# A change to a kernel

A Trainium2 kernel in raw Bass. Each change is traced through the code before it is run; then its result is given, and at the end why.

## The inputs

The reference program's inputs, by name, type and shape:

~~~text
x: float32 [625, 768]
src: int32 [10000]
dst: int32 [10000]
edge_type_4: int32 [10000]
L0_gnn_W1: float32 [4, 768, 768]
L0_gnn_root1: float32 [768, 768]
L0_gnn_b1: float32 [768]
L0_gnn_W2: float32 [4, 768, 768]
L0_gnn_root2: float32 [768, 768]
L0_gnn_b2: float32 [768]
L0_gnn_W3: float32 [4, 768, 768]
L0_gnn_root3: float32 [768, 768]
L0_gnn_b3: float32 [768]
L1_gnn_W1: float32 [768, 768]
L1_gnn_b1: float32 [768]
L1_gnn_W2: float32 [768, 768]
L1_gnn_b2: float32 [768]
L2_gnn_W1: float32 [768, 1024]
L2_gnn_a_src1: float32 [4, 256]
L2_gnn_a_dst1: float32 [4, 256]
L2_gnn_b1: float32 [1024]
L2_gnn_g1: float32 [1024]
L2_gnn_be1: float32 [1024]
L2_gnn_Wr1: float32 [768, 1024]
L2_gnn_br1: float32 [1024]
L2_gnn_W2: float32 [1024, 768]
L2_gnn_a_src2: float32 [1, 768]
L2_gnn_a_dst2: float32 [1, 768]
L2_gnn_b2: float32 [768]
L2_gnn_g2: float32 [768]
L2_gnn_be2: float32 [768]
L2_gnn_Wr2: float32 [1024, 768]
L2_gnn_br2: float32 [768]
L3_gnn_W1: float32 [768, 768]
L3_gnn_a_src1: float32 [8, 96]
L3_gnn_a_dst1: float32 [8, 96]
L3_gnn_b1: float32 [768]
L3_gnn_W2: float32 [768, 768]
L3_gnn_a_src2: float32 [1, 768]
L3_gnn_a_dst2: float32 [1, 768]
L3_gnn_b2: float32 [768]
~~~

## The kernel

This version passes the check below. Parts that the changes do not touch are left out, as marked.

~~~python
from contextlib import ExitStack
import concourse.bass as bass
from concourse import mybir
F32 = mybir.dt.float32
F32R = mybir.dt.float32r
BF16 = mybir.dt.bfloat16
FP16 = mybir.dt.float16
I32 = mybir.dt.int32
I16 = mybir.dt.int16
ALU = mybir.AluOpType
ACT = mybir.ActivationFunctionType
AX = mybir.AxisListType
N = 625
D = 768
E = 10000
BP = 125
NB = N // BP
KC = D // 128
HW = 384
# ... lines 20 to 35 stand in the diff
WRING = 10
OH_RING = 10
RAW = 5
# ... lines 39 to 46 left out
NC = N + 1
BX = BP + 2
EXACT = 4096
# ... lines 50 to 54 left out
WPITCH = HW + 2 * HEADS3
# ... lines 56 to 130 left out
LAYERS = (Q0, Q1, Q2, Q3)
# ... lines 132 to 140 left out
    for at in halves:
# ... lines 142 to 148 left out
class Memory:
    def __init__(self, nc):
        base = (nc.sbuf_base + 63) // 64 * 64
        def at(name, shape, dt, offset):
            return nc.alloc_sbuf_tensor_at(name, shape, dt, offset=base + offset)
# ... lines 154 to 156 left out
        wh = 1536
        wl = wh + WRING * WPITCH * 4
        raw = wl + WRING * WPITCH * 4
        x = raw + RAW * HW * 4
        xn = x + 30144
        ah = xn + D * NB * 4
        al = ah + 50112
        ci = al + 50176
        h = ci + 6272
        bias = h + 6208
        tail = bias + 9216
# ... lines 168 to 170 left out
        self.wh, self.wl = self.wh_pads[:, :, 0:HW], self.wl_pads[:, :, 0:HW]
        self.raw = at("w_raw", [128, RAW, HW], F32, raw)
# ... lines 173 to 175 left out
        self.cnt = at("edge_counts", [128, NREL, NB, NC], I16, ah)
        self.cnt_lo = at("edge_counts_lo", [128, 2, NB, NC], F32R, ah + 25056)
        self.adj = [at(f"adjacency{r}", [128, NB, NC], F32R, al + (NREL - 1 - r) * 12544)
                    for r in range(NREL)]
        self.ctot = at("counts_all", [128, NB, N], I16, ci)
        self.hh = at("h_hi", [128, 2, HX], F32R, h)
        self.hl = at("h_lo", [128, 2, HX], F32R, h + 3104)
        self.bias0 = at("rgcn_bias", [128, RLAYERS, D], F32, bias)
        self.packed = at("packed_sums", [128, NB, NC], F32, ah + 25056)
# ... lines 185 to 198 stand in the diff
        self.src_f = edge("src_f", [128, ET], F32, 960)
# ... lines 200 to 219 stand in the diff
        self.tile_h = edge("tile_h", [128, ET], FP16, 8672)
        self.local_f = edge("local_f", [128, ET], F32, 8832)
# ... lines 222 to 228 stand in the diff
        self.degs = at("degrees", [128, NREL, NB], F32, tail)
        self.inv = at("inv_degrees", [128, NREL, NB], F32, tail + 96)
        self.node = at("node_numbers", [128, 2, NB], F32, tail + 192)
        self.flag = at("row_flags", [128, 2, NB], F32, tail + 256)
# ... lines 233 to 243 left out
        self.xres = at("x_residual", [128, NB, D], F32, ah)
        self.ch = at("gcn_counts_hi", [128, NB, NC], F32R, ah + 15360)
# ... lines 246 to 251 stand in the diff
        self.resid = at("residual_product", [128, NB, HID], F32, ah + 35936)
        self.tiles = at("score_tiles", [128, 12, N], F32, ah + 56416)
# ... lines 254 to 265 left out
        self.al = at("al", [128, NB, 2 * HEADS3], F32, ah + 99008)
# ... lines 267 to 292 left out
def program(nc, x, src, dst, etype, weights, rgcn_bias, gcn_bias, vec, out):
    ctx = ExitStack()
    with ctx:
        nc.disable_value_cache = True
        mem = Memory(nc)
        ps = ctx.enter_context(nc.psum_tensor("psum", [128, 8 * 512], F32))
        def sem(name):
            return ctx.enter_context(nc.semaphore(name))
        consts_ready = sem("consts_ready")
# ... lines 302 to 306 left out
        blocks_known = sem("blocks_known")
        columns_counted = sem("columns_counted")
        columns_ready = sem("columns_ready")
        ranked = sem("ranked")
# ... lines 311 to 314 left out
        sizes_ready = sem("sizes_ready")
        iota_ready = sem("iota_ready")
        place_steps = sem("place_steps")
        place_ready = sem("place_ready")
# ... lines 319 to 321 left out
        sweep_read = sem("sweep_read")
        snapped = sem("snapped")
        odd_ready = sem("odd_ready")
        decoded = sem("decoded")
        ctot_begun = sem("ctot_begun")
        early_root = sem("early_root")
        early_read = sem("early_read")
        adj_ready = sem("adj_ready")
# ... lines 330 to 332 left out
        counts_lo_ready = sem("counts_lo_ready")
# ... lines 334 to 340 left out
        w_hi_ready = sem("w_hi_ready")
        w_lo_ready = sem("w_lo_ready")
# ... lines 343 to 371 left out
        OUT_L = 2 * H_UNITS
# ... lines 373 to 379 stand in the diff
        def bank(b, a=0, e=512, p=BP):
            return ps[0:p, b * 512 + a:b * 512 + e]
# ... lines 382 to 397 left out
        def turn_bank(q, banks):
# ... lines 399 to 406 stand in the diff
                out += [("fill", b), ("perms", b)]
                if 0 <= b - 2 < NB:
# ... lines 409 to 415 stand in the diff
                    if (s, t) in WEIGHTS_AFTER:
                        out.append(("weights",) + WEIGHTS_AFTER[s, t])
                    if t in ROOTS_AFTER[s]:
                        out.append(("root",) + roots.pop(0))
                    if s and t >= 14 and t % 5 == 4 and (t - 14) // 5 < NB:
                        out.append(("odd", s - 1, (t - 14) // 5))
# ... lines 422 to 428 stand in the diff
        gemm_done = sem("gemm_done")
# ... lines 430 to 593 left out
        def _(pool):
            nc.gpsimd.iota(mem.iota[:, :], pattern=[[1, N + 1]], base=0, channel_multiplier=0,
                           allow_small_or_imprecise_dtypes=True)
            nc.gpsimd.memset(mem.ident[:, :], 0.0)
            nc.gpsimd.memset(mem.ones_b[:, :], 1.0)
            nc.gpsimd.memset(mem.before[:, :], 1.0).then_inc(consts_ready, 1)
            pool.wait_ge(consts_ready, 1)
            nc.gpsimd.affine_select(out=mem.ident[:, :], in_=mem.ident[:, :], compare_op=ALU.not_equal, fill=1.0,
                                    base=0, pattern=[[-1, 128]], channel_multiplier=1)
            nc.gpsimd.affine_select(out=mem.before[:, :], in_=mem.before[:, :], compare_op=ALU.is_gt, fill=0.0,
                                    base=0, pattern=[[1, BP]], channel_multiplier=-1).then_inc(consts_ready, 1)
            nc.gpsimd.iota(mem.iota_w[:, :, :], pattern=[[1, 128], [0, BATCH]], base=0, channel_multiplier=0,
                           allow_small_or_imprecise_dtypes=True).then_inc(iota_ready, 1)
            nc.gpsimd.memset(mem.ones[:, :], 1.0)
            nc.gpsimd.iota(mem.node[:, 0, :], pattern=[[BP, NB]], base=1, channel_multiplier=1,
                           allow_small_or_imprecise_dtypes=True)
            nc.gpsimd.iota(mem.node[:, 1, :], pattern=[[-BP, NB]], base=N, channel_multiplier=-1,
# ... lines 611 to 617 stand in the diff
            nc.gpsimd.memset(mem.dinv[:, :], 0.0)
            nc.gpsimd.memset(mem.oh_dst[:, :, N:NC], 1.0).then_inc(consts_ready, 1)
            placed = [0]
            def place_step(ins):
                placed[0] += 1
# ... lines 623 to 645 stand in the diff
                pool.sem_inc(pool_turn, 1)
                nc.gpsimd.tensor_copy(mem.wh[:, slot, :], mem.raw[:, raw_slot, :]).then_inc(w_hi_ready, 1)
                pool.wait_ge(w_hi_ready, c + 1)
                nc.gpsimd.tensor_tensor(mem.wl[:, slot, :], mem.raw[:, raw_slot, :],
                                        mem.wh[:, slot, :].bitcast(F32), ALU.subtract).then_inc(w_lo_ready, 1)
# ... lines 651 to 654 left out
            def split_lo(c0, c1):
                for c in range(c0, c1):
                    pool.wait_ge(w_hi_ready, c + 1)
                    nc.gpsimd.tensor_tensor(mem.wl[:, c % WRING, :], mem.raw[:, c % RAW, :],
                                            mem.wh[:, c % WRING, :].bitcast(F32), ALU.subtract).then_inc(w_lo_ready, 1)
            pool.wait_ge(w_lo_ready, 2 * WRING)
# ... lines 661 to 747 left out
        def _(act):
# ... lines 749 to 754 left out
            act.wait_ge(consts_ready, 1)
# ... lines 756 to 783 stand in the diff
                nc.scalar.activation(mem.xn[0:BP, m, f * HW:(f + 1) * HW], bank(7, 0, HW), ACT.Copy
                                     ).then_inc(early_read, 1)
            def h_hi(i, m, u, scale=None):
                act.wait_ge(h_done, i + 1)
                p, slot = span(m), i % 2
                if scale is None:
                    nc.scalar.activation(mem.hh[0:p, slot, 0:HW], bank(ring_bank(u), 0, HW, p), ACT.Copy
                                         ).then_inc(h_hi_ready, 1)
                else:
                    nc.scalar.activation(mem.hh[0:p, slot, 0:HW], bank(ring_bank(u), 0, HW, p), ACT.Copy,
                                         scale=scale[0:p, m:m + 1]).then_inc(h_hi_ready, 1)
            def first_split(a, e):
                for c in range(a, e):
                    act.wait_ge(raw_loaded[c % RAW], 16 * (c // RAW + 1))
                    if c >= WRING:
                        act.wait_ge(w_used, c - WRING + 1)
                    nc.scalar.activation(mem.wh[:, c % WRING, :], mem.raw[:, c % RAW, :], ACT.Copy
                                         ).then_inc(w_hi_ready, 1)
            FIRST_SPLITS = {(0, 4): (10, 15), (1, 0): (15, 16), (1, 4): (16, 2 * WRING)}
            last_sweep = None
            for step in plan:
                if step[0] == "turn":
                    turn_hi(0, KC, mem.xh, ACT.Copy, step[1])
                    if step[1] in (2, 4):
# ... lines 808 to 840 stand in the diff
            pre_order = list(PRE_SLOTS)
            def load_chunk(c):
# ... lines 843 to 845 left out
                if k == 0:
# ... lines 847 to 850 left out
                    for side in range(2):
                        act.dma_start(mem.pre_rows[:, n % 2, side, 0:width],
                                      vec[A_ROWS[i][side]][a:a + width].rearrange("(a n) -> a n", a=1)
                                      .to_broadcast([128, width])).then_inc(pre_rows_loaded[n % 2], 16)
# ... lines 855 to 1144 left out
        def _(dve):
            steps = [0]
            def link(ins):
                steps[0] += 1
                ins.then_inc(vchain, 1)
                dve.wait_ge(vchain, steps[0])
# ... lines 1151 to 1160 left out
                    ins.then_inc(xT_lo_ready, 1)
            dve.wait_ge(edges_loaded, 48)
# ... lines 1163 to 1204 stand in the diff
                r = b % 2
                if b >= 2:
                    dve.wait_ge(perm_used, b - 1)
                same = mem.same[0:BP, r, :, :]
                nc.vector.tensor_tensor(same, mem.iota_w[0:BP, 0:BLOCK_TILES, :], over_width(mem.tile_h, b, BLOCK_TILES),
                                        ALU.is_equal).then_inc(same_ready, 1)
# ... lines 1211 to 1217 left out
            def sorted_edges():
                dve.wait_ge(sorted_done, 1)
# ... lines 1220 to 1252 stand in the diff
                                            mem.wh[:, c % WRING, :].bitcast(F32), ALU.subtract).then_inc(w_lo_ready, 1)
            dve.wait_ge(iota_ready, 1)
            for step in plan:
                if step[0] == "fill":
# ... lines 1257 to 1271 stand in the diff
                q, slot = span(m), i % 2
                o, p, h = mem.hl[0:q, slot, 0:HW], bank(ring_bank(u), 0, HW, q), mem.hh[0:q, slot, 0:HW].bitcast(F32)
                if scale is None:
                    nc.vector.tensor_tensor(o, p, h, ALU.subtract).then_inc(h_lo_ready, 1)
# ... lines 1276 to 1285 stand in the diff
            dve.wait_ge(sweep_done, SWEEPS)
# ... lines 1287 to 1292 stand in the diff
                    for j in range(2):
                        nc.vector.tensor_copy(t[:, :, N + j:N + j + 1], t[:, :, bass.ds(chosen[j], 1)].bitcast(F32)
# ... lines 1295 to 1316 left out
            def inverse_degrees(r):
                dve.wait_ge(out_done, (r + 1) * NB)
                raw = ps[0:BP, 0:NB * 512].rearrange("p (m n) -> p m n", m=NB)[:, :, HW]
# ... lines 1320 to 1328 left out
                dve.wait_ge(gsqrt_ready, 1)
                nc.vector.reciprocal(mem.dinv[0:BP, :], mem.deg[0:BP, :]).then_inc(dinv_ready, 1)
# ... lines 1331 to 1343 stand in the diff
                nc.vector.scalar_tensor_tensor(v, v.bitcast(F32), mem.keep[96:BX, :], ps[96:BX, 7 * 512:7 * 512 + e - a],
                                               ALU.mult, ALU.add).then_inc(over_read, 1)
# ... lines 1346 to 1455 left out
            def scores_split(i):
                q = LAYERS[i]
                w, first = 2 * q.heads, q.chunk % WRING
# ... lines 1459 to 1468 left out
            def beside(l, f, i):
# ... lines 1470 to 1472 left out
                if l == 0 and f == 0:
# ... lines 1474 to 1480 stand in the diff
                            counts_lo(0, m)
# ... lines 1482 to 1872 left out
        def _(pe):
# ... lines 1874 to 1900 left out
            def aggregate(counts, s, slot, i, after_gemm, free=None, width=HW):
                pe.wait_ge(h_lo_ready, i + 1)
                p = span(s)
                for m in range(NB):
# ... lines 1905 to 1910 left out
                    ins = nc.tensor.matmul(o, a, mem.hh[0:p, slot, 0:width], start=False, stop=(s == NB - 1),
                                           skip_group_check=True)
# ... lines 1913 to 1919 left out
            def agg1(layer, f, s, after_gemm):
# ... lines 1921 to 1924 left out
                if layer == 0 and s == NB - 1:
                    pe.wait_ge(over_read, 2 * NREL + 3)
                aggregate(mem.ch, s, i % 2, i, after_gemm, OUT_L1 + (layer * 2 + f - 1) * NB)
# ... lines 1928 to 1944 stand in the diff
                    ins = nc.tensor.matmul(bank(0, 0, 2 * BLOCK_TILES, 128), mem.perm[0:BP, b % 2, :, c],
                                           mem.goal[0:BP, b % 2, :, :, c].rearrange("p k w -> p (k w)"),
                                           start=(b + c == 0), stop=(b == BATCHES - 1 and c == BATCH - 1),
                                           skip_group_check=True)
                ins.then_inc(sorted_done if b == BATCHES - 1 else perm_used, 1)
            def early(f, m):
                pe.wait_ge(early_read, f * NB + m)
                gemm_block(bank(7, 0, HW), mem.xh, mem.xl, m, KC, f * KC, f * KC, HW, True, owed=(f == 1 and m == 0)
# ... lines 1953 to 1959 stand in the diff
                    if s:
                        pe.wait_ge(sweep_read, (s - 1) * READS + i + 1)
# ... lines 1962 to 1983 stand in the diff
            for step in plan:
# ... lines 1985 to 1996 left out
            pe.wait_ge(sweep_read, SWEEPS * READS)
# ... lines 1998 to 2499 left out
~~~

## The check

Each version is built for the chip and then run in the instruction-level simulator with its race detector on. The run must end, and the outputs must be finite and agree with the reference within bounds. A version can fail by a data race, a semaphore race, a deadlock, NaN or inf, wrong values, a read of memory that it has not written, or a refusal by the build. The simulator fills memory that was never written with NaN and refuses most reads of bytes that still belong to an earlier tile.

## Change 1, to the kernel above

~~~diff
--- before.py
+++ after.py
@@ -20,16 +20,18 @@
 NREL = 4
 RLAYERS = 3
 ET = E // BP
-BLOCK_TILES = 84
+PAIRS = 2
+BUCKETS = PAIRS * NB
+BLOCK_TILES = 88
 GROUP = BLOCK_TILES // 2
 FIELD = GROUP * 128
-BASE = 5632
+BASE = 5664
 MIDDLE = FIELD // 2
 SNAP = 1.5 * 2 ** 23
 BATCH = 8
 BATCHES = ET // BATCH
 DIGITS = 7
-WORDS = BLOCK_TILES // DIGITS
+GROUP_WORDS = -(-GROUP // DIGITS)
 HID = 1024
 HEADS2, C2 = 4, 256
 HEADS3, C3 = 8, 96
@@ -185,14 +187,14 @@
         self.snapped = at("packed_snapped", [128, 2, NC], F32, ah + 37600)
         self.perm = at("slot_onehot", [128, 2, 128, BATCH], FP16, ah + 25056)
         self.goal = at("tile_onehot", [128, 2, 2, BLOCK_TILES, BATCH], FP16, ah + 29152)
-        self.same = at("same_tile", [128, 2, BLOCK_TILES, BATCH], FP16, ah + 34528)
+        self.same = at("same_tile", [128, 2, BLOCK_TILES, BATCH], FP16, ah + 34784)
         self.iota_w = at("iota_wide", [128, 128, BATCH], FP16, ah + 37600)
-        self.odd = at("odd_counts", [128, 2, NC], I16, ah + 42624)
+        self.odd = at("odd_counts", [128, NB, NC], I16, ci)
         self.even = at("even_counts", [128, 2, NC], I16, ah + 45152)
         self.init_cols = at("init_columns", [128, 512], BF16, ah + 47680)
-        self.oh_src = at("onehot_src", [128, GROUP, BP + 1], BF16, al)
-        self.oh_dst = at("onehot_dst", [128, OH_RING, NC], BF16, al + 10592)
-        self.iota = at("iota", [128, N + 1], FP16, al + 23136)
+        self.oh_src = at("onehot_src", [128, BLOCK_TILES, BP + 1], BF16, al)
+        self.oh_dst = at("onehot_dst", [128, OH_RING, NC], BF16, al + 22176)
+        self.iota = at("iota", [128, N + 1], FP16, al + 34720)
         def edge(name, shape, dt, offset):
             return at(name, shape, dt, ci + offset)
         self.edges_i = edge("edges_int", [128, 3, ET], I32, 0)
@@ -200,20 +202,25 @@
         self.dst_f = edge("dst_f", [128, ET], F32, 1280)
         self.typ_f = edge("typ_f", [128, ET], F32, 1600)
         self.code_f = edge("code_f", [128, ET], F32, 1920)
-        self.beyond = edge("beyond_block", [128, NB - 1, ET], F32, 2240)
-        self.inside = edge("inside_block", [128, NB, ET], BF16, 3520)
-        self.ranks = edge("ranks", [128, NB, ET], F32, 4320)
+        self.beyond = at("beyond_bucket", [128, BUCKETS - 1, ET], F32, al + 40000)
+        self.inside = at("inside_bucket", [128, BUCKETS, ET], BF16, al + 42880)
+        self.ranks = at("ranks", [128, BUCKETS, ET], F32, al + 44480)
+        self.place = edge("tile_block", [128, PAIRS * GROUP_WORDS, DIGITS], F32, 2240)
+        self.later = edge("bucket_after", [128, PAIRS * GROUP_WORDS * DIGITS], F32, 2656)
+        self.word_f = edge("word_f", [128, 3 * GROUP_WORDS], F32, 3072)
+        self.word_i = edge("tile_words", [128, 3 * GROUP_WORDS + 1], I32, 3168)
+        self.tile_no = edge("tile_numbers", [128, PAIRS, GROUP_WORDS * DIGITS], F32, 3264)
+        self.lower = edge("lower_buckets", [128, BUCKETS, BUCKETS], F32, 3680)
+        self.sizes = edge("lower_sizes", [128, BUCKETS, BUCKETS], F32, 4096)
+        self.first = edge("bucket_first_slot", [128, BUCKETS], F32, 4512)
+        self.size_i = edge("bucket_tiles_int", [128, 2, BUCKETS], I32, 4576)
+        self.size_f = edge("bucket_tiles", [128, BUCKETS], F32, 4672)
+        self.order_f = edge("order_key", [128, ET], F32, 4736)
+        self.first_pair = edge("dst_of_second_pair", [128, GROUP], F32, 5056)
         self.rank_i = edge("rank_int", [128, 3, ET], I32, 5920)
         self.high_f = edge("high_f", [128, ET], F32, 6880)
         self.tile_f = edge("tile_f", [128, ET], F32, 7200)
-        self.col_sums = edge("column_sums", [128, NB], BF16, 7520)
-        self.size_i = edge("block_tiles_int", [128, 2, NB], I32, 7552)
-        self.size_f = edge("block_tiles", [128, NB], F32, 7616)
-        self.first = edge("block_first_tile", [128, NB], F32, 7648)
-        self.place = edge("tile_block", [128, WORDS, DIGITS], F32, 7680)
-        self.later = edge("block_after", [128, BLOCK_TILES], F32, 9216)
-        self.word_f = edge("word_f", [128, WORDS], F32, 8032)
-        self.word_i = edge("tile_words", [128, WORDS], I32, 8096)
+        self.col_sums = edge("column_sums", [128, BUCKETS], BF16, 7520)
         self.key_h = edge("key_h", [128, ET], FP16, 8192)
         self.code_h = edge("code_h", [128, ET], FP16, 8352)
         self.slot_h = edge("slot_h", [128, ET], FP16, 8512)
@@ -222,7 +229,7 @@
         self.s_odd = edge("sorted_odd", [128, BLOCK_TILES], F32, 9760)
         self.s_src = edge("sorted_src", [128, BLOCK_TILES], F32, 10112)
         self.s_val = edge("sorted_value", [128, BLOCK_TILES], F32, 10464)
-        self.dst_pair = edge("dst_of_pair", [128, 2, BLOCK_TILES], F32, 11520)
+        self.dst_pair = edge("dst_of_sweep", [128, 3, GROUP], F32, 11520)
         self.before = at("strictly_before", [128, BP], BF16, tail + 3072)
         self.init_rows = at("init_rows", [128, BP], BF16, tail + 3328)
         self.ones_b = at("ones_bf16", [128, 2], BF16, tail + 3584)
@@ -246,6 +253,9 @@
         self.cl = at("gcn_counts_lo", [128, NB, NC], F32R, ah + 27904)
         self.cf = at("gcn_counts", [128, NB, NC], F32, ah + 27904)
         self.row_sum = at("row_sums", [128, NB], F32, tail + 3616)
+        self.offset = at("count_offset", [128, PAIRS], F32, tail + 3648)
+        self.swap = at("first_pair_longer", [128, 1], F32, tail + 3680)
+        self.added_i = at("added_relation", [128, 1], I32, tail + 3712)
         self.bias1 = at("gcn_bias", [128, 2, D], F32, bias)
         self.diag = at("mask_diagonal", [128, BP], F32, ah + 68928)
         self.feat = at("features", [128, 1028 * NB], F32, ah + 15360)
@@ -373,7 +383,7 @@
         OUT_L1 = RLAYERS * OUT_L
         H_L1 = RLAYERS * H_LAYER
         TAIL = NC - 512
-        SWEEPS = 4
+        SWEEPS = 3
         READS = NB + 2
         PER_SWEEP = NB
         MASK_HALVES = ((0, 3 * BP), (3 * BP, N))
@@ -399,8 +409,8 @@
             return banks[q % len(banks)]
         def ring_bank(u):
             return 5 + u % 2
-        ROOTS_AFTER = ((13, 27), (20,), (13, 27), (13, 27))
-        WEIGHTS_AFTER = {(2, 16): (WRING, 15), (2, 32): (15, 16), (3, GROUP - 1): (16, 2 * WRING)}
+        ROOTS_AFTER = ((8, 17, 26, 35), (14, 24, 34), (22,))
+        WEIGHTS_AFTER = {(0, 4): (RAW, RAW + 1), (1, 10): (WRING, 15)}
         def adjacency_plan():
             out, roots = [], [(f, m) for f in range(2) for m in range(NB)]
             for b in range(BATCHES):
@@ -409,7 +419,7 @@
                     out.append(("turn", b - 2))
                 if 0 <= b - 4 < NB:
                     out.append(("lower", b - 4))
-            out += [("weights", 0, RAW), ("sorted",), ("weights", RAW, WRING)]
+            out += [("weights", 0, RAW), ("sorted",)]
             for s in range(SWEEPS):
                 for t in range(GROUP):
                     out.append(("tile", s, t))
@@ -422,7 +432,6 @@
                 out.append(("sweep", s))
                 if s < SWEEPS - 1:
                     out.append(("root",) + roots.pop(0))
-            out += [("odd", SWEEPS - 1, m) for m in range(NB)]
             return out
         plan = adjacency_plan()
         block = ctx.enter_context(nc.Block())
@@ -611,7 +620,13 @@
                            allow_small_or_imprecise_dtypes=True)
             nc.gpsimd.memset(mem.init_rows[0:2, :], -float(MIDDLE))
             nc.gpsimd.memset(mem.init_cols[0:2, :], 1.0).then_inc(consts_ready, 1)
-            pool.wait_ge(consts_ready, 3)
+            nc.gpsimd.iota(mem.tile_no[:, :, :], pattern=[[128 * GROUP, PAIRS], [128, GROUP_WORDS * DIGITS]], base=0,
+                           channel_multiplier=0, allow_small_or_imprecise_dtypes=True)
+            nc.gpsimd.memset(mem.lower[:, :, :], 128.0).then_inc(consts_ready, 1)
+            pool.wait_ge(consts_ready, 4)
+            nc.gpsimd.affine_select(out=mem.lower[:, :, :], in_=mem.lower[:, :, :], compare_op=ALU.is_gt, fill=0.0,
+                                    base=0, pattern=[[1, BUCKETS], [-1, BUCKETS]], channel_multiplier=0
+                                    ).then_inc(consts_ready, 1)
             pool.wait_ge(blocks_known, 1)
             nc.gpsimd.memset(mem.init_cols[0:1, :], float(BASE))
             nc.gpsimd.memset(mem.pick[:, :, :].bitcast(F32), 0.0)
@@ -623,23 +638,36 @@
                 ins.then_inc(place_steps, 1)
                 pool.wait_ge(place_steps, placed[0])
             def place_tiles():
-                first, size = mem.first, mem.size_f
+                first, swap = mem.first, mem.swap[0:1, :]
+                tiles, later = mem.tile_no[0:1, :, :].rearrange("p a b -> p (a b)"), mem.later[0:1, :]
+                place = mem.place[0:1, :, :].rearrange("p a b -> p (a b)")
+                words = [mem.word_f[0:1, i * GROUP_WORDS:(i + 1) * GROUP_WORDS] for i in range(3)]
+                both = mem.word_f[0:1, 0:PAIRS * GROUP_WORDS]
                 pool.wait_ge(sizes_ready, 1)
-                place_step(nc.gpsimd.tensor_copy(first[0:1, 0:1], size[0:1, 0:1]))
-                for b in range(1, NB - 1):
-                    place_step(nc.gpsimd.tensor_tensor(first[0:1, b:b + 1], first[0:1, b - 1:b], size[0:1, b:b + 1], ALU.add))
-                iota, place = mem.iota[0:1, 0:BLOCK_TILES], mem.place[0:1, :, :].rearrange("p a b -> p (a b)")
-                later = mem.later[0:1, :]
-                place_step(nc.gpsimd.tensor_scalar(place, iota, first[0:1, 0:1], None, ALU.is_ge))
-                for b in range(1, NB - 1):
-                    place_step(nc.gpsimd.tensor_scalar(later, iota, first[0:1, b:b + 1], None, ALU.is_ge))
+                nc.gpsimd.tensor_scalar(mem.word_i[0:1, 3 * GROUP_WORDS:], swap, float(GROUP * (BP + 1)), None, ALU.mult)
+                place_step(nc.gpsimd.tensor_scalar(place, tiles, first[0:1, 1:2], None, ALU.is_ge))
+                for b in range(2, BUCKETS):
+                    place_step(nc.gpsimd.tensor_scalar(later, tiles, first[0:1, b:b + 1], float(1 - NB if b == NB else 1),
+                                                       ALU.is_ge, ALU.mult))
                     place_step(nc.gpsimd.tensor_tensor(place, place, later, ALU.add))
-                place_step(nc.gpsimd.tensor_copy(mem.word_f[0:1, :], mem.place[0:1, :, DIGITS - 1]))
+                place_step(nc.gpsimd.tensor_copy(both, mem.place[0:1, :, DIGITS - 1]))
                 for i in reversed(range(DIGITS - 1)):
-                    place_step(nc.gpsimd.tensor_scalar(mem.word_f[0:1, :], mem.word_f[0:1, :], 8.0, None, ALU.mult))
-                    place_step(nc.gpsimd.tensor_tensor(mem.word_f[0:1, :], mem.word_f[0:1, :], mem.place[0:1, :, i], ALU.add))
-                nc.gpsimd.tensor_scalar(mem.word_i[0:1, :], mem.word_f[0:1, :], 128.0, None, ALU.mult).then_inc(place_ready, 1)
+                    place_step(nc.gpsimd.tensor_scalar(both, both, 8.0, None, ALU.mult))
+                    place_step(nc.gpsimd.tensor_tensor(both, both, mem.place[0:1, :, i], ALU.add))
+                place_step(nc.gpsimd.tensor_tensor(words[2], words[1], words[0], ALU.subtract))
+                place_step(nc.gpsimd.tensor_scalar(words[2], words[2], swap, None, ALU.mult))
+                place_step(nc.gpsimd.tensor_tensor(words[2], words[2], words[0], ALU.add))
+                nc.gpsimd.tensor_scalar(mem.word_i[0:1, 0:3 * GROUP_WORDS], mem.word_f[0:1, :], 128.0, None, ALU.mult
+                                        ).then_inc(place_ready, 1)
             place_tiles()
+            def first_lower(a, e):
+                for c in range(a, e):
+                    pool.wait_ge(w_hi_ready, c + 1)
+                    pool.wait_ge(w_lo_ready, c)
+                    nc.gpsimd.tensor_tensor(mem.wl[:, c % WRING, :], mem.raw[:, c % RAW, :],
+                                            mem.wh[:, c % WRING, :].bitcast(F32), ALU.subtract).then_inc(w_lo_ready, 1)
+            first_lower(RAW + 1, WRING)
+            first_lower(15, 2 * WRING)
             def split(c, slot, raw_slot, turn):
                 pool.wait_ge(w_used, c - WRING + 1)
                 pool.wait_ge(raw_loaded[raw_slot], 16 * turn)
@@ -756,28 +784,25 @@
             for r in range(NREL):
                 ins = nc.scalar.activation(mem.cnt[:, r, NB - 1, :], mem.iota[:, :], ACT.Copy, scale=0.0)
             ins.then_inc(counts_cleared, 1)
-            def read_sweep(s):
+            def read_bank(m):
+                nc.scalar.activation(mem.packed[0:BP, m, 0:512], bank(m), ACT.Copy).then_inc(sweep_read, 1)
+            def read_tails(s):
                 act.wait_ge(sweep_done, s + 1)
                 act.wait_ge(decoded, s * PER_SWEEP)
                 nc.scalar.activation(mem.packed[0:BP, 0:4, 512:NC],
                                      bank(5).rearrange("p (m n) -> p m n", m=4)[:, :, 0:TAIL], ACT.Copy
                                      ).then_inc(sweep_read, 1)
                 nc.scalar.activation(mem.packed[0:BP, 4, 512:NC], bank(6, 0, TAIL), ACT.Copy).then_inc(sweep_read, 1)
-                for m in range(NB):
-                    nc.scalar.activation(mem.packed[0:BP, m, 0:512], bank(m), ACT.Copy).then_inc(sweep_read, 1)
             def read_odd(s, m):
                 t = mem.snapped[0:BP, m % 2, :]
-                if m == 0:
-                    act.wait_ge(sweep_read, (s + 1) * READS)
+                act.wait_ge(sweep_read, s * READS + (m + 3 if s == SWEEPS - 1 else READS))
                 nc.scalar.activation(t, mem.packed[0:BP, m, :], ACT.Copy, bias=SNAP, scale=1.0 / BASE
                                      ).then_inc(snapped, 1)
                 act.wait_ge(snapped, s * NB + m + 1)
                 if s < 2:
                     o = mem.cnt[0:BP, 2 * s + 1, m, :]
                 else:
-                    o = mem.odd[0:BP, m % 2, :]
-                    if m >= 2:
-                        act.wait_ge(decoded, s * PER_SWEEP + m - 1)
+                    o = mem.odd[0:BP, m, :]
                 nc.scalar.activation(o, t, ACT.Copy, bias=-SNAP).then_inc(odd_ready, 1)
             def root_out(f, m):
                 act.wait_ge(early_root, f * NB + m + 1)
@@ -808,33 +833,37 @@
                         first_split((step[1] - 2) // 2 * RAW, step[1] // 2 * RAW)
                 elif step[0] == "root":
                     root_out(*step[1:])
+                    if step[1:] in FIRST_SPLITS:
+                        first_split(*FIRST_SPLITS[step[1:]])
                     if last_sweep is not None:
                         for m in range(2, NB):
                             read_odd(last_sweep, m)
                         last_sweep = None
-                    if step[1:] in FIRST_SPLITS:
-                        first_split(*FIRST_SPLITS[step[1:]])
                 elif step[0] == "sweep":
-                    read_sweep(step[1])
+                    read_tails(step[1])
+                    for m in range(NB):
+                        read_bank(m)
+                        if step[1] == SWEEPS - 1:
+                            read_odd(step[1], m)
                     if step[1] < SWEEPS - 1:
                         read_odd(step[1], 0)
                         read_odd(step[1], 1)
                         last_sweep = step[1]
             def counts_cast(r, m):
-                act.wait_ge(decoded, (2 + r // 2) * PER_SWEEP + m + 1)
+                act.wait_ge(decoded, (SWEEPS - 1) * PER_SWEEP + m + 1)
                 p = span(m)
-                nc.scalar.activation(mem.adj[r][0:p, m, :], mem.cnt[0:p, r, m, :], ACT.Copy).then_inc(adj_ready, 1)
-            for m in range(NB):
-                counts_cast(0, m)
+                nc.scalar.activation(mem.adj[r][0:p, m, :], mem.cnt[0:p, r, m, :], ACT.Identity,
+                                     bias=mem.offset[0:p, r // 2:r // 2 + 1]).then_inc(adj_ready, 1)
+            counts_cast(0, 0)
             for i in range(H_LAYER):
-                if i < 3:
-                    for m in ((0,), (1, 2), (3, 4))[i]:
-                        read_odd(SWEEPS - 1, m)
                 h_hi(i, i % NB, i)
+                if i < NB - 1:
+                    counts_cast(0, i + 1)
                 if i < (NREL - 1) * NB:
                     counts_cast(1 + i // NB, i % NB)
                 if i == NB - 1:
-                    nc.scalar.activation(mem.ctot[0:BP, :, :], mem.cnt[0:BP, 0, :, 0:N], ACT.Copy).then_inc(ctot_begun, 1)
+                    nc.scalar.activation(mem.ctot[0:BP, :, :], mem.cnt[0:BP, 0, :, 0:N], ACT.Identity,
+                                         bias=mem.offset[0:BP, 0:1]).then_inc(ctot_begun, 1)
                 if i == H_UNITS + 2:
                     act.wait_ge(gdeg_ready, 1)
                     nc.scalar.activation(mem.deg[0:BP, :], mem.deg[0:BP, :], ACT.Sqrt).then_inc(gsqrt_ready, 1)
@@ -1163,42 +1192,49 @@
             for i, t in enumerate((mem.src_f, mem.dst_f, mem.typ_f)):
                 ins = nc.vector.tensor_copy(t[0:BP, :], mem.edges_i[0:BP, i, :])
             link(ins)
-            for b in range(1, NB):
-                ins = nc.vector.tensor_scalar(mem.beyond[0:BP, b - 1, :], mem.src_f[0:BP, :], float(BP * b), None, ALU.is_ge)
+            link(nc.vector.tensor_scalar(mem.high_f[0:BP, :], mem.typ_f[0:BP, :], 2.0, 1.0, ALU.is_ge, ALU.mult))
+            link(nc.vector.scalar_tensor_tensor(mem.order_f[0:BP, :], mem.high_f[0:BP, :], float(N), mem.src_f[0:BP, :],
+                                                ALU.mult, ALU.add))
+            for b in range(1, BUCKETS):
+                ins = nc.vector.tensor_scalar(mem.beyond[0:BP, b - 1, :], mem.order_f[0:BP, :], float(BP * b), None, ALU.is_ge)
             link(ins)
             nc.vector.tensor_scalar(mem.inside[0:BP, 0, :], mem.beyond[0:BP, 0, :], -1.0, 1.0, ALU.mult, ALU.add)
-            nc.vector.tensor_copy(mem.inside[0:BP, NB - 1, :], mem.beyond[0:BP, NB - 2, :])
-            nc.vector.tensor_tensor(mem.inside[0:BP, 1:NB - 1, :], mem.beyond[0:BP, 0:NB - 2, :],
-                                    mem.beyond[0:BP, 1:NB - 1, :], ALU.subtract).then_inc(blocks_known, 1)
-            nc.vector.tensor_scalar(mem.high_f[0:BP, :], mem.typ_f[0:BP, :], 2.0, 1024.0, ALU.is_ge, ALU.mult)
+            nc.vector.tensor_copy(mem.inside[0:BP, BUCKETS - 1, :], mem.beyond[0:BP, BUCKETS - 2, :])
+            nc.vector.tensor_tensor(mem.inside[0:BP, 1:BUCKETS - 1, :], mem.beyond[0:BP, 0:BUCKETS - 2, :],
+                                    mem.beyond[0:BP, 1:BUCKETS - 1, :], ALU.subtract).then_inc(blocks_known, 1)
             link(nc.vector.tensor_reduce(mem.tile_f[0:BP, :], mem.beyond[0:BP, :, :].rearrange("p b t -> p t b"),
                                          AX.X, ALU.add))
-            nc.vector.tensor_tensor(mem.key_h[0:BP, :], mem.high_f[0:BP, :], mem.dst_f[0:BP, :], ALU.add)
+            nc.vector.scalar_tensor_tensor(mem.key_h[0:BP, :], mem.high_f[0:BP, :], 1024.0, mem.dst_f[0:BP, :],
+                                           ALU.mult, ALU.add)
             nc.vector.tensor_scalar(mem.local_f[0:BP, :], mem.tile_f[0:BP, :], -float(BP), 128.0, ALU.mult, ALU.add)
-            link(nc.vector.scalar_tensor_tensor(mem.code_f[0:BP, :], mem.high_f[0:BP, :], -2.0 / 1024.0, mem.typ_f[0:BP, :],
+            link(nc.vector.scalar_tensor_tensor(mem.code_f[0:BP, :], mem.high_f[0:BP, :], -2.0, mem.typ_f[0:BP, :],
                                                 ALU.mult, ALU.add))
-            nc.vector.tensor_tensor(mem.local_f[0:BP, :], mem.local_f[0:BP, :], mem.src_f[0:BP, :], ALU.add)
+            nc.vector.tensor_tensor(mem.local_f[0:BP, :], mem.local_f[0:BP, :], mem.order_f[0:BP, :], ALU.add)
             link(nc.vector.tensor_scalar(mem.code_f[0:BP, :], mem.code_f[0:BP, :], 256.0, None, ALU.mult))
             nc.vector.tensor_tensor(mem.code_h[0:BP, :], mem.code_f[0:BP, :], mem.local_f[0:BP, :], ALU.add)
             dve.wait_ge(columns_counted, 1)
-            nc.vector.tensor_copy(mem.col_sums[0:ET, :], ps[0:ET, 0:NB]).then_inc(columns_ready, 1)
+            nc.vector.tensor_copy(mem.col_sums[0:ET, :], ps[0:ET, 0:BUCKETS]).then_inc(columns_ready, 1)
             dve.wait_ge(ranked, 1)
-            nc.vector.tensor_scalar(mem.size_i[0:BP, 0, :], bank(2, 0, NB), 127.0, None, ALU.add)
-            link(nc.vector.tensor_tensor(mem.ranks[0:BP, :, :], bank(1, 0, NB * ET).rearrange("p (b t) -> p b t", b=NB),
-                                         mem.inside[0:BP, :, :], ALU.mult))
-            nc.vector.tensor_scalar(mem.size_i[0:BP, 1, :], mem.size_i[0:BP, 0, :], 7, None, ALU.logical_shift_right)
+            link(nc.vector.tensor_scalar(mem.size_i[:, 0, :], bank(3, 0, BUCKETS, 128), 127.0, None, ALU.add))
+            link(nc.vector.tensor_scalar(mem.size_i[:, 1, :], mem.size_i[:, 0, :], 7, None, ALU.logical_shift_right))
+            link(nc.vector.tensor_copy(mem.size_f[:, :], mem.size_i[:, 1, :]))
+            dve.wait_ge(consts_ready, 5)
+            link(nc.vector.tensor_tensor(mem.sizes[:, :, :], mem.lower[:, :, :],
+                                         mem.size_f[:, :].unsqueeze(1).to_broadcast([128, BUCKETS, BUCKETS]), ALU.mult))
+            link(nc.vector.tensor_reduce(mem.first[:, :], mem.sizes[:, :, :], AX.X, ALU.add))
+            nc.vector.tensor_scalar(mem.swap[:, :], mem.first[:, NB:NB + 1], 128.0 * (GROUP + 1), None, ALU.is_ge
+                                    ).then_inc(sizes_ready, 1)
+            for b in range(BUCKETS):
+                ins = nc.vector.scalar_tensor_tensor(mem.ranks[0:BP, b, :], bank(1 + b // NB, b % NB * ET, (b % NB + 1) * ET),
+                                                     mem.first[0:BP, b:b + 1], mem.inside[0:BP, b, :], ALU.add, ALU.mult)
+            link(ins)
             link(nc.vector.tensor_reduce(mem.tile_f[0:BP, :], mem.ranks[0:BP, :, :].rearrange("p b t -> p t b"),
                                          AX.X, ALU.add))
-            nc.vector.tensor_copy(mem.size_f[0:BP, :], mem.size_i[0:BP, 1, :]).then_inc(sizes_ready, 1)
             link(nc.vector.tensor_copy(mem.rank_i[0:BP, 0, :], mem.tile_f[0:BP, :]))
             nc.vector.tensor_scalar(mem.rank_i[0:BP, 1, :], mem.rank_i[0:BP, 0, :], 127, None, ALU.bitwise_and)
             link(nc.vector.tensor_scalar(mem.rank_i[0:BP, 2, :], mem.rank_i[0:BP, 0, :], 7, None, ALU.logical_shift_right))
             nc.vector.tensor_copy(mem.slot_h[0:BP, :], mem.rank_i[0:BP, 1, :])
-            link(nc.vector.tensor_copy(mem.tile_f[0:BP, :], mem.rank_i[0:BP, 2, :]))
-            for b in range(NB - 1):
-                link(nc.vector.scalar_tensor_tensor((mem.tile_f if b < NB - 2 else mem.tile_h)[0:BP, :],
-                                                    mem.beyond[0:BP, b, :], mem.size_f[0:BP, b:b + 1],
-                                                    mem.tile_f[0:BP, :], ALU.mult, ALU.add))
+            link(nc.vector.tensor_copy(mem.tile_h[0:BP, :], mem.rank_i[0:BP, 2, :]))
             def over_width(t, b, width):
                 return t[0:BP, b * BATCH:(b + 1) * BATCH].unsqueeze(1).to_broadcast([BP, width, BATCH])
             def fill(b):
@@ -1220,33 +1256,45 @@
                 p, q = bank(0, 0, BLOCK_TILES, 128), bank(0, BLOCK_TILES, 2 * BLOCK_TILES, 128)
                 nc.vector.tensor_scalar(mem.s_odd[:, :], q, 256.0, None, ALU.is_ge)
                 nc.vector.tensor_scalar(mem.s_src[:, :], q, -128.0, None, ALU.add)
-                nc.vector.tensor_copy(mem.dst_pair[:, 0, :], p)
-                link(nc.vector.tensor_scalar(mem.dst_pair[:, 1, :], p, -1024.0, None, ALU.add))
+                nc.vector.tensor_copy(mem.dst_pair[:, 0, :], p[:, 0:GROUP])
+                nc.vector.tensor_scalar(mem.dst_pair[:, 1, :], p[:, GROUP:], -1024.0, None, ALU.add)
+                link(nc.vector.tensor_scalar(mem.first_pair[:, :], p[:, 0:GROUP], -1024.0, None, ALU.add))
                 nc.vector.tensor_scalar(mem.s_val[:, :], mem.s_odd[:, :], float(BASE - 1), 1.0, ALU.mult, ALU.add)
                 link(nc.vector.scalar_tensor_tensor(mem.s_src[:, :], mem.s_odd[:, :], -256.0, mem.s_src[:, :],
                                                     ALU.mult, ALU.add))
+            def last_sweep_keys():
+                t = mem.dst_pair[:, 2, :]
+                nc.vector.tensor_scalar(mem.added_i[0:1, :], mem.swap[0:1, :], -2.0, 2.0, ALU.mult, ALU.add)
+                nc.vector.tensor_scalar(mem.offset[:, 0:1], mem.swap[:, :], -float(MIDDLE), float(MIDDLE), ALU.mult, ALU.add)
+                nc.vector.tensor_scalar(mem.offset[:, 1:2], mem.swap[:, :], float(MIDDLE), None, ALU.mult)
+                link(nc.vector.scalar_tensor_tensor(t, mem.dst_pair[:, 1, :], 1024.0, mem.first_pair[:, :], ALU.add, ALU.subtract))
+                link(nc.vector.scalar_tensor_tensor(t, t, mem.swap[:, :], mem.first_pair[:, :], ALU.mult, ALU.add))
             def onehots(s, t):
-                n, j = s * GROUP + t, (s // 2) * GROUP + t
+                n = s * GROUP + t
                 if n >= OH_RING:
                     dve.wait_ge(onehot_used, n - OH_RING + 1)
-                if s % 2 == 0:
-                    nc.vector.tensor_scalar(mem.oh_src[:, t, 0:BP], mem.iota[:, 0:BP], mem.s_src[:, j:j + 1],
-                                            mem.s_val[:, j:j + 1], ALU.is_equal, ALU.mult)
-                nc.vector.tensor_scalar(mem.oh_dst[:, n % OH_RING, 0:N], mem.iota[:, 0:N], mem.dst_pair[:, s % 2, j:j + 1],
+                if s < PAIRS:
+                    nc.vector.tensor_scalar(mem.oh_src[:, n, 0:BP], mem.iota[:, 0:BP], mem.s_src[:, n:n + 1],
+                                            mem.s_val[:, n:n + 1], ALU.is_equal, ALU.mult)
+                nc.vector.tensor_scalar(mem.oh_dst[:, n % OH_RING, 0:N], mem.iota[:, 0:N], mem.dst_pair[:, s, t:t + 1],
                                         None, ALU.is_equal).then_inc(onehot_ready, 1)
             def decode(s, m):
-                r, q = 2 * (s % 2), s // 2
                 dve.wait_ge(odd_ready, s * NB + m + 1)
                 v = mem.packed[0:BP, m, :]
-                e_all, o_all = mem.cnt[0:BP, r, m, :], mem.cnt[0:BP, r + 1, m, :]
-                if q == 0:
-                    nc.vector.scalar_tensor_tensor(e_all, o_all, -float(BASE), v, ALU.mult, ALU.add).then_inc(decoded, 1)
+                if s < PAIRS:
+                    nc.vector.scalar_tensor_tensor(mem.cnt[0:BP, 2 * s, m, :], mem.cnt[0:BP, 2 * s + 1, m, :], -float(BASE), v,
+                                                   ALU.mult, ALU.add).then_inc(decoded, 1)
                 else:
-                    e, o = mem.even[0:BP, m % 2, :], mem.odd[0:BP, m % 2, :]
+                    e, o = mem.even[0:BP, m % 2, :], mem.odd[0:BP, m, :]
                     link(nc.vector.scalar_tensor_tensor(e, o, -float(BASE), v, ALU.mult, ALU.add))
-                    nc.vector.scalar_tensor_tensor(e_all, e, 2.0 * MIDDLE, e_all, ALU.add, ALU.add)
-                    nc.vector.scalar_tensor_tensor(o_all, o, 2.0 * MIDDLE, o_all, ALU.add, ALU.add).then_inc(decoded, 1)
+                    for t, at in ((e, added[0]), (o, added[0] + 1)):
+                        c = mem.cnt[0:BP, bass.ds(at, 1), m, :].rearrange("p a n -> p (a n)")
+                        ins = nc.vector.scalar_tensor_tensor(c, t, 2.0 * MIDDLE, c, ALU.add, ALU.add)
+                    ins.then_inc(decoded, 1)
+            added = []
             def weights_lo(a, e):
+                if a == WRING:
+                    dve.wait_ge(w_lo_ready, WRING)
                 for c in range(a, e):
                     dve.wait_ge(w_hi_ready, c + 1)
                     nc.vector.tensor_tensor(mem.wl[:, c % WRING, :], mem.raw[:, c % RAW, :],
@@ -1257,15 +1305,17 @@
                     fill(step[1])
                 elif step[0] == "sorted":
                     sorted_edges()
-                    dve.wait_ge(consts_ready, 4)
+                    dve.wait_ge(consts_ready, 6)
                     dve.wait_ge(counts_cleared, 1)
                 elif step[0] == "weights":
                     weights_lo(*step[1:])
                 elif step[0] == "lower":
                     turn_lo(0, KC, mem.xh, mem.xl, False, step[1])
                 elif step[0] == "tile":
+                    if step[1:] == (1, 0):
+                        last_sweep_keys()
                     onehots(*step[1:])
-                elif step[0] == "odd" and step[1] < SWEEPS - 1:
+                elif step[0] == "odd":
                     decode(*step[1:])
             def h_lo(i, m, u, scale=None):
                 dve.wait_ge(h_hi_ready, i + 1)
@@ -1276,10 +1326,11 @@
                 else:
                     nc.vector.scalar_tensor_tensor(o, p, scale[0:q, m:m + 1], h, ALU.mult, ALU.subtract
                                                    ).then_inc(h_lo_ready, 1)
-            dve.wait_ge(decoded, 3 * PER_SWEEP)
-            link(nc.vector.tensor_tensor(mem.row_sum[0:BP, :], mem.cnt[0:BP, 0, :, N], mem.cnt[0:BP, 1, :, N], ALU.add))
+            dve.wait_ge(decoded, PAIRS * PER_SWEEP)
+            link(nc.vector.tensor_reduce(mem.row_sum[0:BP, :], mem.cnt[0:BP, :, :, N].rearrange("p r m -> p m r"),
+                                         AX.X, ALU.add))
             for j in range(2):
-                ins = nc.vector.scalar_tensor_tensor(mem.flag[0:BP, j, :], mem.row_sum[0:BP, :], float(EXACT),
+                ins = nc.vector.scalar_tensor_tensor(mem.flag[0:BP, j, :], mem.row_sum[0:BP, :], float(EXACT - NREL * MIDDLE),
                                                      mem.node[0:BP, j, :], ALU.is_ge, ALU.mult)
             link(ins)
             nc.vector.tensor_reduce(mem.cand[0:BP, :], mem.flag[0:BP, :, :], AX.X, ALU.max).then_inc(cand_ready, 1)
@@ -1287,6 +1338,8 @@
             for t, v in ((mem.hh, 1.0), (mem.hl, 0.0)):
                 ins = nc.vector.memset(t[:, :, HW:HX].bitcast(F32), v)
             link(ins)
+            added.append(dve.value_load(mem.added_i[0:1, 0:1], min_val=0, max_val=2))
+            decode(SWEEPS - 1, 0)
             chosen = []
             def extra_columns():
                 for t in (mem.xh, mem.xl):
@@ -1331,13 +1384,14 @@
             def add_counts(r, m):
                 if r == 1 and m == 0:
                     dve.wait_ge(ctot_begun, 1)
-                link(nc.vector.tensor_tensor(mem.ctot[0:BP, m, :], mem.ctot[0:BP, m, :], mem.cnt[0:BP, r, m, 0:N],
-                                             ALU.add))
+                link(nc.vector.scalar_tensor_tensor(mem.ctot[0:BP, m, :], mem.cnt[0:BP, r, m, 0:N],
+                                                    mem.offset[0:BP, r // 2:r // 2 + 1], mem.ctot[0:BP, m, :],
+                                                    ALU.add, ALU.add))
             def counts_lo(r, m):
                 dve.wait_ge(adj_ready, r * NB + m + 1)
-                nc.vector.tensor_tensor(mem.cnt_lo[0:BP, r % 2, m, :], mem.cnt[0:BP, r, m, :],
-                                        mem.adj[r][0:BP, m, :].bitcast(F32), ALU.subtract
-                                        ).then_inc(counts_lo_ready, 1)
+                nc.vector.scalar_tensor_tensor(mem.cnt_lo[0:BP, r % 2, m, :], mem.cnt[0:BP, r, m, :],
+                                               mem.offset[0:BP, r // 2:r // 2 + 1], mem.adj[r][0:BP, m, :].bitcast(F32),
+                                               ALU.add, ALU.subtract).then_inc(counts_lo_ready, 1)
             def over_rows(n, t, a, e):
                 dve.wait_ge(over_done, n + 1)
                 v = t[96:BX, NB - 1, a:e]
@@ -1474,7 +1528,7 @@
                     if i == 0:
                         rows_over()
                     if i < 3:
-                        for m in ((0,), (1, 2), (3, 4))[i]:
+                        for m in ((1, 2), (3,), (4,))[i]:
                             decode(SWEEPS - 1, m)
                     if i == 3:
                         for m in range(NB):
@@ -1928,17 +1982,21 @@
             def count_blocks():
                 pe.wait_ge(consts_ready, 2)
                 pe.wait_ge(blocks_known, 1)
-                for b in range(NB):
+                for b in range(BUCKETS):
                     nc.tensor.matmul(ps[0:ET, b:b + 1], mem.inside[0:BP, b, :], mem.ones_b[0:BP, 0:1], start=True, stop=True)
-                nc.tensor.matmul(bank(1, 0, NB * ET), mem.before[0:BP, :],
-                                 mem.inside[0:BP, :, :].rearrange("p b t -> p (b t)"), start=True, stop=False,
-                                 skip_group_check=True).then_inc(columns_counted, 1)
+                for h in range(PAIRS):
+                    ins = nc.tensor.matmul(bank(1 + h, 0, NB * ET), mem.before[0:BP, :],
+                                           mem.inside[0:BP, h * NB:(h + 1) * NB, :].rearrange("p b t -> p (b t)"),
+                                           start=True, stop=False, skip_group_check=True)
+                ins.then_inc(columns_counted, 1)
                 pe.wait_ge(columns_ready, 1)
-                for b in range(NB):
-                    nc.tensor.matmul(bank(1, b * ET, (b + 1) * ET), mem.col_sums[0:ET, b:b + 1].to_broadcast([ET, BP]),
-                                     mem.before[0:ET, 0:ET], start=False, stop=True, skip_group_check=True)
-                nc.tensor.matmul(bank(2, 0, NB), mem.ones_b[0:ET, 0:1].to_broadcast([ET, BP]), mem.col_sums[0:ET, :],
-                                 start=True, stop=True).then_inc(ranked, 1)
+                nc.tensor.matmul(bank(3, 0, BUCKETS, 128), mem.ones_b[0:ET, 0:1].to_broadcast([ET, 128]),
+                                 mem.col_sums[0:ET, :], start=True, stop=True)
+                for b in range(BUCKETS):
+                    ins = nc.tensor.matmul(bank(1 + b // NB, b % NB * ET, (b % NB + 1) * ET),
+                                           mem.col_sums[0:ET, b:b + 1].to_broadcast([ET, BP]),
+                                           mem.before[0:ET, 0:ET], start=False, stop=True, skip_group_check=True)
+                ins.then_inc(ranked, 1)
             def permute(b):
                 pe.wait_ge(perm_ready, b + 1)
                 for c in range(BATCH):
@@ -1953,7 +2011,7 @@
                            ).then_inc(early_root, 1)
             def begin_sweep(s):
                 pe.wait_ge(onehot_ready, s * GROUP + 1)
-                pe.wait_ge(consts_ready, 4)
+                pe.wait_ge(consts_ready, 6)
                 if s == 0:
                     pe.wait_ge(xT_lo_ready, UNITS)
                 for i, b in enumerate((5, 6, 0, 1, 2, 3, 4)):
@@ -1962,22 +2020,27 @@
                     w = TAIL if b == 6 else 512
                     nc.tensor.matmul(bank(b, 0, w), mem.init_rows[0:2, :], mem.init_cols[0:2, 0:w], start=True, stop=False,
                                      skip_group_check=True)
-            words = []
+            words, half = [], []
             def load_words():
                 pe.wait_ge(place_ready, 1)
                 words[:] = nc.values_load_multi_w_load_instructions(
-                    mem.word_i[0:1, 0:WORDS], engines=[mybir.EngineType.PE], min_val=0,
+                    mem.word_i[0:1, 0:3 * GROUP_WORDS], engines=[mybir.EngineType.PE], min_val=0,
                     max_val=512 * (8 ** DIGITS - 1) // 7)[1]
+                half.append(pe.value_load(mem.word_i[0:1, 3 * GROUP_WORDS:], min_val=0, max_val=GROUP * (BP + 1)))
             def tile_sums(s, t):
                 if t == 0:
                     begin_sweep(s)
                 n = s * GROUP + t
-                place, word, k = pe.alloc_register(f"place{n}"), words[(s // 2 * GROUP + t) // DIGITS], t % DIGITS
+                place, word, k = pe.alloc_register(f"place{n}"), words[s * GROUP_WORDS + t // DIGITS], t % DIGITS
                 pe.reg_alu(place, word >> 3 * k if k else word, 896, ALU.bitwise_and)
                 v = pe.snap(place, donate=True, min_val=0, max_val=128 * (NB - 1))
                 pe.wait_ge(onehot_ready, n + 1)
+                if s < PAIRS:
+                    sources = mem.oh_src[:, n, 0:BP]
+                else:
+                    sources = mem.oh_src[:, :, :].rearrange("p t n -> p (t n)")[:, bass.ds(half[0] + t * (BP + 1), BP)]
                 for w, o in ((0, ps[0:BP, bass.ds(v * 4, 512)]), (512, ps[0:BP, bass.ds(v + NB * 512, TAIL)])):
-                    ins = nc.tensor.matmul(o, mem.oh_src[:, t, 0:BP], mem.oh_dst[:, n % OH_RING, w:w + 512 if w == 0 else NC],
+                    ins = nc.tensor.matmul(o, sources, mem.oh_dst[:, n % OH_RING, w:w + 512 if w == 0 else NC],
                                            start=False, stop=(t == GROUP - 1), skip_group_check=True)
                 ins.then_inc(sweep_done if t == GROUP - 1 else onehot_used, 1)
             count_blocks()
~~~

### Trace

1. The hunks in order.
 - Constants: PAIRS=2, BUCKETS=10, BLOCK_TILES 88, GROUP 44, FIELD 5632, BASE 5664, MIDDLE 2816, GROUP_WORDS=7.
 - Memory: `same`, `odd` (now at `ci`), `oh_dst`, `iota`, and beyond/inside/ranks moved, and `oh_src` grew; new edge tensors and new tail tensors.
 - SWEEPS 3; ROOTS_AFTER, WEIGHTS_AFTER and the plan change.
 - Pool: `tile_no`, `lower`, `place_tiles`, `first_lower`.
 - Act: `read_tails`/`read_bank`/`read_odd`, `counts_cast` with offset.
 - DVE: ordering, ranks, keys, decode, `value_load`, `add_counts`, `counts_lo`.
 - PE: `count_blocks`, `load_words`, `tile_sums`.

2. Layout from `al`. `oh_src` is 88*126*2 = 22176 bytes, ending where `oh_dst` starts. `oh_dst` is 10*626*2 = 12520, ending at 34696, before `iota` at 34720. `iota` takes 1252 and ends at 35972. `beyond` at 40000 takes 9*80*4 = 2880, `inside` at 42880 takes 1600, `ranks` at 44480 takes 3200 and ends at 47680. All lie under 50176.

3. Layout from `ci`. `place` 2240+2*7*7*4=392 ends 2632; `later` 2656+392=3048; `word_f` 21*4=84 from 3072 ends 3156; `word_i` 22*4=88 from 3168 ends 3256; `tile_no` 3264+392=3656; `lower` 3680+400=4080; `sizes` 4096+400=4496; `first` 4512+40; `size_i` 4576+80=4656; `size_f` 4672+40=4712; `order_f` 4736+320=5056; `first_pair` 5056+176=5232; `rank_i` 5920. `edges_i` is 960 bytes. These are disjoint. `col_sums` 7520+20 is free.

4. `odd` is [128,5,626] I16, 6260 bytes from `ci`, and covers `word_i`, `first_pair` and part of `rank_i`. It is first written at sweep 2. `word_i` is read by PE in `load_words` before the tiles. `read_odd` for s=2 follows `sweep_done` 3, which PE signals after them. `first_pair` is read by DVE in `last_sweep_keys` before sweep 1's tiles. `place` and `later` on Pool finish before `place_ready`, which PE awaits. `lower` and `sizes` are used before `sizes_ready`. `ctot`, at the same base, [128,5,625] I16, shares these bytes. Does Act's `ctot` write at i == NB-1 come before DVE's reads of `odd`? The write follows `counts_cast(0, 4)`, issued at i=3, which waits `decoded` >= 15, and the last decode (m=4) has then read `odd`. Closed.

5. FP16 area from `ah+25056`: `perm` is 2*128*8*2 = 4096, ending 29152. `goal` is 2*2*88*8*2 = 5632, ending 34784. `same` is 2*88*8*2 = 2816, ending 37600, where `iota_w` starts. Exact fit. `iota_w` shares bytes with `snapped`; the first sweep is after `sorted`, so fills are done.

6. Tail tensors: `row_sum` 3616+20, `offset` 3648+8, `swap` 3680+4, `added_i` 3712+4. The tail tensor that follows is in omitted lines; the total cannot be formed.

7. Is a slot capacity broken? 10 buckets over 10000 edges, 88 tiles, 11264 slots. Ceilings add at most 10 tiles: 79+9 = 88. Could the first pair need over 44 tiles while `swap` is 1 for 45 or more? `first[NB]` is 128 times the tiles of lower buckets, with threshold 128*45. If pair 0 has 46 tiles, pair 1 starts at 46, sweep 1 covers 44..87, and tiles 44, 45 hold pair-0 edges. In sweep 1 their destination minus 1024 is negative, so no match. Sweep 2 with swap=1 uses `t*(swap)+first_pair`, where t = (dst_pair1+1024) - first_pair, giving raw p of the second half, hence pair 0 only. With swap=0, keys are first half minus 1024, pair-1 edges in group 0. Right.

8. Which bank does each tile use? `place` counts b>=1 starts, with -4 for b=5 (float(1-NB)), so bucket 5 returns to block 0. At swap=0 words[2] = words[0]; at swap=1, words[1]. For a boundary tile: bucket 4 tile in group 1 has place 4, fine. `is_ge` with 128*44 for pair 1, `tile_no` pattern [[5632,2],[128,49]]: tile 44 is entry 49, value 5632. Right. Entries beyond t=43 are never used, and their places stay 0..4. Words of 7 octal digits times 128: largest 128*(4's) = 128*1198372, about 1.5e8. Is that exact in fp32? The 21-bit integer is exact and times 128 is a power of two. Closed. max_val 512*(8^7-1)/7 matches.

9. The half offset: `word_i[21]` = swap*44*126 = 5544, and t*126 is added. The highest is 5544+43*126+125 = 11087 against 88*126 = 11088. In bounds. It is written by an unchained Pool op before place steps; the final `place_ready` increments from another Pool instruction. The Trainium skill says each Q7 core does its share in order; both writes lie on partition 0, so one core. Later place_step waits also follow in Pool order.

10. `size_i`: `bank(3,0,10,128)` is [128,10]; matmul lhsT [80,128] broadcast. BP=125 became 128 partitions so `size_f` etc. are written on all. `lower` is written by memset, on Pool, then `affine_select` after `consts_ready` 4. Values i-j>0 keep 128. Right. Before this change `consts_ready` total was 4: the oh_dst memset gave the fourth. Now the sequence is 1 (memset before), 2 (affine), 3 (init_cols), 4 (lower memset), 5 (lower select), 6 (oh_dst). DVE waits 5, then 6; PE waits 6. Pool's wait 4 follows its own four increments; the select at 5 does not wait before `init_cols[0:1]`. Does count 5 mean lower? Pool's 6 cannot arrive before 5, as an increment needs all eight cores done and each core is in order, so 5 completes first. Pool meanwhile waits `blocks_known`, unordered with `lower`, but in-order completion holds.

11. DVE: `high_f` is now 0/1, `order_f` = 625*high+src, blocks of 125 match bucket = pair*5+block. `beyond` sum gives bucket 0..9; local = order -125*bucket+128. `key_h` = 1024*high+dst, at most 1648, exact in FP16. `tile_h` <= 87, good. Ranks: (rank + first)*inside, ranks < 10000+, exact. Bank 1+b//5, 400 columns fp32 fit 512. `first` is written chained before. Is `ranks` at `al+44480` clean for `ci`? `al+50176 = ci`, fine. `adj[0]` sits at al+37632..50176 and `cnt_lo` elsewhere; `beyond` is dead by then. Yet `init_cols` is at ah+47680, of 1024 bytes, ending 48704 under 50112.

12. Packed arithmetic: BASE-1 = 5663 with `s_val` BF16. 5664 = 177*32, eight bits; fits BF16. 5632 range: even sum field is ±MIDDLE with counts up to 5632 per tile group: 44*128. BASE > FIELD leaves snapping |e/BASE| <= 2816/5664 < 0.5. Packed total reaches 5664*2816+2816 = 15.95M < 2^24. `init_rows` -2816 = 11*256 and exact. Initial value is -MIDDLE*(BASE+1) via two rows. Good.

13. `cnt` is now biased: decode at s<2 stores count-2816. The last sweep adds e + 5632 + cnt: e = c-2816, so cnt = c_total - 5632 + 5632 = total; for the unadded pair it stays -2816. Hmm check: e + 2*MIDDLE + cnt = (c-2816)+5632+(c0-2816) = total, so offset is 0 for the added pair. swap=1 adds pair 0 (`added_i` = 0), offset[0]=0, offset[1]=MIDDLE. Consistent. EXACT - 4*MIDDLE: row_sum of 4 relations each biased, taken before the last sweep. Previously the sum was over only relations 0, 1 after 15 decodes; candidates now miss spill counts from sweep 2. Is a row over 4096 possibly missed? The old wait on decoded 15 of 20 also excluded the last sweep; the old r was 2*(s%2), and s=0,1 covered both pairs' group 0, s=2,3 group 1, with cnt 0, 1 complete after s=2.

14. Now the row sum column N: `oh_dst[:, :, N:NC]` is 1 for every edge, regardless of key match. So column N counts all edges placed in that bank, over both relations of parity. In sweeps 0 and 1 every tile is visited, so column N of cnt sums over all four relations to the full row total minus 4*MIDDLE. Full total of edges per source row: complete after sweep 1. That matches EXACT - NREL*MIDDLE = -7168. The exact reasons hold. In I16, fine. The last sweep alters column N of cnt afterwards; does another reader use it? `adj` copies column N, and the old version had a double count there too, in that both keys of a group added ones. The reader is in left-out lines.

15. Ordering of `value_load` on DVE: `added_i` is written in `last_sweep_keys` by an unchained op followed by two linked ops. The Trainium skill says the Vector queue is FIFO, and vchain link waits cover later ops, which end after it. `added_i` is I32 on partition 0. Then `row_sum` reads cnt while Act's `read_odd` s=2 writes `odd`, not cnt. Fine. `decode(2,0)` is before `chosen`, then m=1..4 after.

16. Is a deadlock possible in Act? `counts_cast(0,0)` waits decoded 11; `decode(2,0)` precedes `h_hi(0)`. DVE before it raises `cand_ready`; `hh` memset etc. `dve.wait_ge(sweep_done, 3)`. Then `counts_cast(0,1)` at i=0 after `h_hi(0)` needs decoded 12, from beside i=0 on DVE, after h_lo(0) needing h_hi 0. `h_hi(1)` comes after. i=1 needs m=2, decoded in i=0. i=2 needs m=3 decoded at i=1; i=3 needs m=4 at i=2. And `counts_cast(1,...)` order: at i=0 Act casts (0,1) then (1,0); at i=1 (0,2) and (1,1). `adj_ready` order is then 0,0;0,1;1,0;0,2;1,1;0,3;1,2;0,4;1,3. Yet `counts_lo(r, m)` waits `adj_ready >= r*NB+m+1`. For (0,2) it waits 3, but the third increment is (1,0). In the printed code `counts_lo(0, m)` runs at i == 3, all m: (0,4) waits 5, which is met after (1,1) at i=1. Does anything else order it? DVE at i=3 has passed `h_lo(3)`, needing `h_hi_ready` 4, and Act issues `h_hi(3)` after (0,3),(1,2) at i=2. (0,4) is issued at i=3 after `h_hi(3)`. So `counts_lo(0,4)` reads `adj[0][:,4,:]` while only `adj_ready` >= 5 holds, and by then the count is already 7.

17. Is the step 16 count right, given `if i < NB - 1` and `if i < (NREL-1)*NB` run in the same iteration? `counts_cast(1 + i // NB, i % NB)` at i=0 gives (1,0). So yes: by end of i=2 Act has issued 1+2*3 = 7 casts. (0,4) is the eighth, and nothing in the wait value 5 covers it. What orders DVE's read against Act's write of `adj[0][m=4]`? Only `h_hi(3)`, which precedes that write. DVE does `counts_lo` for m=0..3 first, so the write may land in time, but no semaphore orders the pair. PE's use of `adj` through `adj_ready` is in left-out lines, with the same numbering risk. An unordered read-after-write is what the race detector reports.

18. Weighing. The layouts, sweep algebra and Pool order close. The forecast failure is `counts_lo(0, 4)` on Vector against the Scalar write of `adj[0]` block 4: the wait for 5 is met by casts of relation 1. Unseen ordering by an extra wait between `beside` units is the remaining doubt.

Verdict before the run: it fails with a data race (chance of passing: 14 in 100).

### Result

The version failed with a data race.

~~~text
RaceCondition: Single-core race (core 0)
WRITE(adjacency0_59) without proper synchronization with prior op READ(adjacency0_59) which is DVE instruction #393, but this WRITE is only synchronized with DVE instructions through #387.
Prior Instruction I-3778 : DVE TensorScalarPtr wait:S[adj_ready]>=5 out=[dt.float32r@edge_counts_lo_58_set+2504:[[6260, 125], [1, 626]]] in=[dt.int16@edge_counts_57_set+2504:[[12520, 125], [1, 626]], dt.float32@count_offset_135_set:[[2, 125], [1, 1]], dt.float32@adjacency0_59_set+2504:[[3130, 125], [1, 626]]] op0=AluOpType.add reverse0=False op1=AluOpType.subtract reverse1=False apply_transpose=False is_tensor_scalar_addr=False is_scalar_tensor_tensor=True is_tensor_tensor_scan=False negate_second_output=False  update:S[counts_lo_ready]++1
Current Instruction I-1294 : ACT Activation wait:S[decoded]>=15 out=[dt.float32r@adjacency0_59_set+2504:[[3130, 127], [1, 626]]] in=[dt.int16@edge_counts_57_set+2504:[[12520, 127], [1, 626]], dt.float32@count_offset_135_set:[[2, 127], [1, 1]], 1, 0] func=ActivationFunctionType.Identity  update:S[adj_ready]++1
~~~

## Trying a fix

Step 16 finds it: I-3778 is counts_lo(0, 4) with adj_ready>=5, I-1294 the cast of (0, 4), the eighth increment. Relation 0's casts now count 1, 2, 4, 6, 8, so its waits must too; relation 1's numbers already cover theirs. Keeping the cast order spares its users.

~~~diff
--- before.py
+++ after.py
@@ -1389,5 +1389,5 @@
                                                     ALU.add, ALU.add))
             def counts_lo(r, m):
-                dve.wait_ge(adj_ready, r * NB + m + 1)
+                dve.wait_ge(adj_ready, max(r * NB + m + 1, 2 * m))
                 nc.vector.scalar_tensor_tensor(mem.cnt_lo[0:BP, r % 2, m, :], mem.cnt[0:BP, r, m, :],
                                                mem.offset[0:BP, r // 2:r // 2 + 1], mem.adj[r][0:BP, m, :].bitcast(F32),
~~~

The waits for relation 0 become 1, 2, 4, 6 and 8, each the place of its own cast; relations 1 to 3 keep theirs. The eighth cast follows h_hi(3) and needs only decoded 15, already given before unit 3, so a deadlock is unlikely. The left-out Tensor waits on adj_ready likely lean on h_lo_ready for order. Faults in later, unprinted parts or in tail space remain the main risk. Chance of passing: 70 in 100.

The patched version passed the check.

The run confirms that a wait for 8 covers the cast of block 4 in the simulator's order; the patched version was not run on a chip. The patch cures the fault and keeps the interleaved casts. It gives up the single formula: `2 * m` is tied to that cast order and must change with it. The waits for blocks 2 and 3 were short too and are mended, though no run tested them alone; both casts come before `h_hi(3)`, so the Vector wait for it in `h_lo`, whose call stands in left-out lines, may already have ordered them. The forecast's words on Tensor waits guess at left-out lines.

## Why change 1 failed

The rule is that a computed wait such as `r * NB + m + 1` protects its reader only if the increments up to that value include the one of the write that the reader needs, or one of a later compute instruction of the writing engine; otherwise something else must order the two. A changed order may keep this, as it does for relation 1. Before the change `for m in range(NB): counts_cast(0, m)` stood ahead of the loop, so all five relation 0 casts incremented `adj_ready` first. The Trainium skill's overview says that engines run in parallel, ordered only by semaphores, and that unsynced access is a real hazard. A chip could therefore subtract stale bytes in `counts_lo`; not run.

The trace in hindsight. The forecast was right. Steps 16 and 17 decided it, and the message settles step 17's doubt whether the write "may land in time": the simulated read came first. Step 12 says "`s_val` BF16"; `s_val` is F32, and the BF16 rounding happens in `oh_src`, where 5664 is exact. Step 13's "candidates now miss spill counts from sweep 2" is false, as step 14 itself finds: column N already counts every tile after sweeps 0 and 1. Steps 6 and 14 leave the tail total and the readers of column N to left-out lines; the patched version passed with both unchanged. Step 16's "DVE at i=3 has passed `h_lo(3)`" also rests on left-out lines.

To carry over. When a change reorders increments of a semaphore whose waits compute a position such as `r * NB + m + 1`, list the new increment order and check that each wait value still includes the write that its reader needs, or that another wait orders the two.
